# A change to a kernel

A Trainium2 kernel in Tile for eight cores. Each change is traced through the code before it is run; then its result is given, and at the end why.

## The inputs

From the reference program:

~~~python
kernel_name = 'mk_hybrid_d1_jaxref_r4_f88e99'
~~~

The reference program's inputs, by name, type and shape, before any split over the cores:

~~~text
L0_attn_a_x: bfloat16 [8, 1024, 256]
L0_attn_a_ln_w: bfloat16 [256]
L0_attn_a_ln_b: bfloat16 [256]
L0_attn_a_Wq: bfloat16 [256, 256]
L0_attn_a_Wk: bfloat16 [256, 256]
L0_attn_a_Wv: bfloat16 [256, 512]
L0_attn_a_Wg: bfloat16 [256, 512]
L0_attn_a_g_norm_w: bfloat16 [128]
L0_attn_a_Wo: bfloat16 [512, 256]
L0_attn_b_wq: bfloat16 [256, 256]
L0_attn_b_bq: bfloat16 [256]
L0_attn_b_wk: bfloat16 [256, 256]
L0_attn_b_bk: bfloat16 [256]
L0_attn_b_wv: bfloat16 [256, 256]
L0_attn_b_bv: bfloat16 [256]
L0_attn_b_wo: bfloat16 [256, 256]
L0_attn_b_bo: bfloat16 [256]
L0_attn_b_rel_bias: bfloat16 [32, 16]
L0_ffn_W_r: bfloat16 [256, 256]
L0_ffn_W_k: bfloat16 [256, 256]
L0_ffn_W_v: bfloat16 [256, 256]
L0_ffn_mu_r: bfloat16 [256]
L0_ffn_mu_k: bfloat16 [256]
~~~

## The kernel

This version passes the check below.

~~~python
import contextlib
import ml_dtypes
import numpy as np
import concourse.bass as bass
from concourse import mybir
from concourse.libnrt import PhysicalAddress
from concourse.replica_groups import (
    get_dma_mask_from_physical,
    logical_to_physical_core_id,
)
BF = mybir.dt.bfloat16
F32 = mybir.dt.float32
ACT = mybir.ActivationFunctionType
ALU = mybir.AluOpType
EPS = 1e-5
L_MIN, L_MAX = 1e-30, 1e30
T, D, NB = 1024, 256, 8
bf16 = ml_dtypes.bfloat16
def input_shard_spec():
    return {"L0_attn_a_x": (("core_a", "core_b", "hbm"), None, None)}
def _tables():
    p = np.arange(128)
    t = np.arange(T)
    d = p % 64
    inv = 1.0 / 10000.0 ** (np.arange(0, 64, 2, dtype=np.float64) / 64)
    ang = t[None, :] * inv[d % 32][:, None]
    sign = np.where(d < 32, -1.0, 1.0)[:, None]
    cos, sin = np.cos(ang), np.sin(ang) * sign
    cs = np.zeros((128, NB, 2, 4, 128))
    for s in range(4):
        pair = s % 2
        h = 2 * pair + p // 64
        g = np.log(1.0 - 2.0 ** (-5.0 - h))[:, None] * (t[None, :] + 1)
        w = np.exp(g) * 64**-0.5 if s < 2 else np.exp(-g)
        cs[:, :, 0, s, :] = (cos * w).reshape(128, NB, 128)
        cs[:, :, 1, s, :] = (sin * w).reshape(128, NB, 128)
    ident = np.eye(128)
    flip = np.eye(128)[::-1]
    causal = (p[None, :] >= p[:, None]).astype(np.float64)
    same = (p[:, None] // 32 == p[None, :] // 32) * (p[:, None] % 32 < 16).astype(np.float64)
    pick = same * (p[:, None] % 32 < 16) * (p[None, :] % 32 == 16)
    ones = np.ones((128, 1))
    n = np.arange(384) - 127
    bucket = np.where(
        n < 16,
        np.maximum(n, 0),
        np.minimum(
            31,
            16
            + (
                np.log(np.maximum(n, 1).astype(np.float32) / np.float32(16))
                / np.float32(np.log(128 / 16))
                * np.float32(16)
            ).astype(np.int32),
        ),
    )
    oneh = np.zeros((128, 384 + 128))
    oneh[bucket, np.arange(384)] += 1.0
    oneh[31, :384] -= 1.0
    oneh[0, 384:] += 1.0
    oneh[31, 384:] -= 1.0
    const = np.concatenate([ident, causal, flip, same, pick, oneh, ones, np.ones((128, 4))], axis=1)
    return cs.astype(bf16), const.astype(bf16)
def kernel(tc, ins, outs):
    nc = tc.nc
    v, g, a, pe, sp = nc.vector, nc.gpsimd, nc.scalar, nc.tensor, nc.sync
    out = outs[0]
    cs_np, const_np = _tables()
    cs_d = nc.inline_tensor(cs_np.reshape(128, -1), name="rope_tab")
    const_d = nc.inline_tensor(const_np, name="const_tab")
    NC_ = const_np.shape[1]
    kc_d = nc.dram_tensor("standin_scratch", [4, 128], BF)
    toep_d = nc.dram_tensor("toep_scratch", [16, 384], BF)
    blog_d = nc.dram_tensor("log_bias_scratch", [16, 384], F32)
    groups = [list(range(8))]
    with (
        tc.sbuf_pool(name="const", bufs=1) as cp,
        tc.sbuf_pool(name="state", bufs=1) as st,
        tc.sbuf_pool(name="ovl", bufs=1) as ov,
        tc.sbuf_pool(name="work", bufs=3) as wk,
        tc.sbuf_pool(name="probs", bufs=5) as pr,
        tc.psum_pool(name="pacc", bufs=1) as pacc,
    ):
        banks = contextlib.ExitStack()
        P = {
            "s": banks.enter_context(tc.psum_pool(name="psa", bufs=3)),
            "r": banks.enter_context(tc.psum_pool(name="pre", bufs=2)),
            "f": banks.enter_context(tc.psum_pool(name="pff", bufs=1)),
            "q": banks.enter_context(tc.psum_pool(name="pqq", bufs=1)),
        }
        x_all = st.tile([128, NB, D], BF, name="x_all")
        x_in = ins["L0_attn_a_x"][0].rearrange("(n p) d -> p n d", p=128)
        const = cp.tile([128, NC_], BF, name="const")
        cs = ov.tile([128, NB, 2, 4, 128], BF, name="cs", offset=16384)
        cs_src = cs_d[:].rearrange("p (n c s t) -> p n c s t", n=NB, c=2, s=4)
        def wload(name, kt, n, off=None):
            if off is None:
                t_ = cp.tile([128, kt, n], BF, name=name)
            else:
                t_ = ov.tile([128, kt, n], BF, name=name, offset=off)
            sp.dma_start(t_[:], ins[name].rearrange("(k p) n -> p k n", p=128))
            return t_
        vrow = ov.tile([16, 128], BF, name="vrow", offset=7168)
        brow = cp.tile([128, 4, 32], BF, name="brow")
        g.memset(brow[:], 0.0)
        relb = cp.tile([128, 16], BF, name="relb")
        g.memset(relb[:], 0.0)
        sp.dma_start(x_all[:, 0:2], x_in[:, 0:2])
        sp.dma_start(const[:, 0:256], const_d[:, 0:256])
        wq = wload("L0_attn_a_Wq", 2, 256)
        wk_ = wload("L0_attn_a_Wk", 2, 256)
        vecs = [("L0_attn_a_ln_w", 2), ("L0_attn_a_ln_b", 2), ("L0_ffn_mu_r", 2), ("L0_ffn_mu_k", 2), ("L0_attn_a_g_norm_w", 1)]
        row = 0
        for nm, k in vecs:
            sp.dma_start(vrow[row:row + k, :], ins[nm].rearrange("(k p) -> k p", p=128))
            row += k
        sp.dma_start(cs[:, 0], cs_src[:, 0])
        wv = wload("L0_attn_a_Wv", 2, 512)
        wg = wload("L0_attn_a_Wg", 2, 512)
        sp.dma_start(cs[:, 1], cs_src[:, 1])
        raw = {}
        def rload(i, nm):
            raw[nm] = wload(nm, 2, 256, off=1024 * i)
        sp.dma_start(const[:, 256:NC_], const_d[:, 256:NC_])
        sp.dma_start(relb[0:32, :], ins["L0_attn_b_rel_bias"][:, :])
        rload(0, "L0_ffn_W_r")
        rload(1, "L0_ffn_W_k")
        rload(2, "L0_ffn_W_v")
        wo_r = wload("L0_attn_a_Wo", 4, 256)
        rload(3, "L0_attn_b_wk")
        rload(4, "L0_attn_b_wq")
        for i, nm in enumerate(["L0_attn_b_bq", "L0_attn_b_bk"]):
            sp.dma_start(brow[4 * i:4 * i + 4, :, 0:16], ins[nm].rearrange("(g r i) -> g r i", g=4, r=4))
        sp.dma_start(brow[4:8, :, 16], const_d[4:8, 1153:1157])
        sp.dma_start(x_all[:, 2:8], x_in[:, 2:8])
        sp.dma_start(cs[:, 2:4], cs_src[:, 2:4])
        rload(5, "L0_attn_b_wv")
        bvb = cp.tile([128, 256], BF, name="bvb")
        bob = cp.tile([128, 256], BF, name="bob")
        sp.dma_start(bvb[:], ins["L0_attn_b_bv"][:].partition_broadcast(128))
        sp.dma_start(bob[:], ins["L0_attn_b_bo"][:].partition_broadcast(128))
        rload(6, "L0_attn_b_wo")
        sp.dma_start(cs[:, 4:8], cs_src[:, 4:8])
        ident = const[:, 0:128]
        causal = const[:, 128:256]
        flip = const[:, 256:384]
        same = const[:, 384:512]
        pick = const[:, 512:640]
        oneh = const[:, 640:1024]
        oneh0 = const[:, 1024:1152]
        onec = const[:, 1152:1153]
        wqr = cp.tile([128, 2, 256], BF, name="wqr")
        wkr = cp.tile([128, 2, 256], BF, name="wkr")
        for src, dst, cp_ in ((wq, wqr, a.copy), (wk_, wkr, g.tensor_copy)):
            sv = src[:].rearrange("p k (h e) -> p (k h) e", e=64)
            dv = dst[:].rearrange("p k (h e) -> p (k h) e", e=64)
            cp_(dv[:, :, 0:32], sv[:, :, 32:64])
            cp_(dv[:, :, 32:64], sv[:, :, 0:32])
        psw = pacc.tile([128, 16], BF, name="ps_vecs", tag="acc")
        pe.transpose(psw[:, 0:9], vrow[0:9, :], ident[0:9, 0:9])
        vf = cp.tile([128, 16], F32, name="vf")
        v.tensor_copy(vf[:, 0:9], psw[:, 0:9])
        lnwf, lnbf, gnwf = vf[:, 0:2], vf[:, 2:4], vf[:, 8:9]
        muf = vf[:, 4:8]
        nmuf = vf[:, 9:13]
        wo_s = wo_r
        bqk = cp.tile([128, 8], BF, name="bqk")
        def setup_scales():
            v.tensor_scalar(nmuf, muf, -1.0, 1.0, ALU.mult, ALU.add)
            v.tensor_scalar(wo_s[:], wo_r[:], gnwf, 0.5, ALU.mult, ALU.mult)
        def setup_bqk():
            ps = pacc.tile([128, 8], BF, name="ps_bqk", tag="acc")
            pe.transpose(ps[:], brow[0:8].rearrange("g r i -> g (r i)"), ident[0:8, 0:8])
            v.tensor_copy(bqk[:], ps[:])
        def wtrans(nm, key):
            ps = pacc.tile([128, 4, 128], BF, name="ps_tr", tag="acc")
            r_ = raw[nm]
            for kt in range(2):
                for dt_ in range(2):
                    pe.transpose(ps[:, kt * 2 + dt_, :], r_[:, dt_, kt * 128:kt * 128 + 128], ident)
            return ps
        def wplain(nm, scale=None):
            ps = wtrans(nm, nm)
            t_ = cp.tile([128, 2, 256], BF, name="T" + nm)
            src = ps[:].rearrange("p (k d) e -> p k (d e)", k=2)
            if scale is None:
                a.copy(t_[:], src)
            else:
                v.tensor_scalar(t_[:], src, scale, None, ALU.mult)
            return t_
        def wslot(nm):
            ps = wtrans(nm, nm)
            t_ = cp.tile([128, 2, 16, 32], BF, name="S" + nm)
            v.memset(t_[:].rearrange("p k h e -> p (k h e)").bitcast(F32), 0.0)
            a.copy(t_[:, :, :, 0:16], ps[:].rearrange("p (k d) (h e) -> p k (d h) e", k=2, e=16))
            return t_
        def setup_standin():
            sqw = wk.tile([128, 2, 512], BF, name="sqw", bufs=1)
            wf = W["bk"][:].rearrange("p k h e -> p k (h e)")
            a.activation(sqw[:], wf, ACT.Square)
            ps = pacc.tile([128, 4], F32, name="ps_kn", tag="acc")
            for gi in range(4):
                for kt in range(2):
                    pe.matmul(ps[:, gi:gi + 1], lhsT=sqw[:, kt, gi * 128:gi * 128 + 128], rhs=onec, start=(kt == 0), stop=(kt == 1))
            bsq = wk.tile([128, 4], F32, name="bsq", bufs=1)
            v.tensor_tensor(bsq[:], bqk[:, 4:8], bqk[:, 4:8], ALU.mult)
            nsq = wk.tile([128, 4], BF, name="nsq", bufs=1)
            v.tensor_tensor(nsq[:], ps[:], bsq[:], ALU.add)
            ps2 = pacc.tile([128, 4], F32, name="ps_kn2", tag="acc")
            pe.matmul(ps2[:], lhsT=same, rhs=nsq[:], start=True, stop=True)
            yield
            ks = wk.tile([128, 4], F32, name="ks", bufs=1)
            v.tensor_copy(ks[:], ps2[:])
            kr_ = wk.tile([128, 4], F32, name="krms", bufs=1)
            g.tensor_tensor(kr_[:], ks[:], phalf[:], ALU.pow)
            kb_ = wk.tile([128, 4], BF, name="krmsb", bufs=1)
            v.tensor_scalar(kb_[:], kr_[:], -2.3 / 3.19, None, ALU.mult)
            v.tensor_tensor(Wc[:], pick.unsqueeze(1).to_broadcast([128, 4, 128]), kb_[:].unsqueeze(2).to_broadcast([128, 4, 128]), ALU.mult)
            kcol = wk.tile([128, 4], BF, name="kcol", bufs=1)
            v.tensor_scalar(kcol[:], kr_[:], 1.15 / 3.19, None, ALU.mult)
            yield
            pst = pacc.tile([4, 128], BF, name="ps_kc", tag="acc")
            pe.transpose(pst[:], kcol[:], ident)
            krow = wk.tile([4, 128], BF, name="krow", bufs=1)
            v.tensor_copy(krow[:], pst[:])
            sp.dma_start(kc_d[:], krow[:])
            kbc = wk.tile([128, 16], BF, name="kbc", bufs=1)
            kcv = kc_d[:].rearrange("g (r i) -> (g r) i", i=32)[:, 0]
            sp.dma_start(kbc[:], kcv.partition_broadcast(128))
            wsum = wk.tile([128, 2, 16], F32, name="wsum", bufs=1)
            v.tensor_reduce(wsum[:], W["bq"][:, :, :, 0:16], axis=mybir.AxisListType.X, op=ALU.add)
            v.tensor_tensor(W["bq"][:, :, :, 16], wsum[:], kbc[:].unsqueeze(1).to_broadcast([128, 2, 16]), ALU.mult)
        def wshift(nm, m):
            ps = wtrans(nm, nm)
            ta = cp.tile([128, 2, 256], BF, name="A" + nm)
            tb_ = cp.tile([128, 2, 256], BF, name="B" + nm)
            src = ps[:].rearrange("p (k d) e -> p k (d e)", k=2)
            for kt in range(2):
                v.tensor_scalar(ta[:, kt], src[:, kt], muf[:, m * 2 + kt:m * 2 + kt + 1], None, ALU.mult)
                v.tensor_scalar(tb_[:, kt], src[:, kt], nmuf[:, m * 2 + kt:m * 2 + kt + 1], None, ALU.mult)
            return ta, tb_
        nhalf = cp.tile([128, 4], F32, name="nhalf")
        v.memset(nhalf[:], -0.5)
        phalf = cp.tile([128, 4], F32, name="phalf")
        v.memset(phalf[:], 0.5)
        Wc = cp.tile([128, 4, 128], BF, name="Wc")
        ET = cp.tile([128, 16, 2, 128], BF, name="ET")
        e0 = cp.tile([128, 16], BF, name="e0")
        blog0 = cp.tile([128, 16], F32, name="blog0")
        def setup_bias():
            psv = pacc.tile([16, 384], F32, name="ps_vec", tag="acc")
            pe.matmul(psv[:], lhsT=relb[:], rhs=oneh, start=True, stop=True)
            vec = wk.tile([16, 384], BF, name="vec", bufs=1)
            a.activation(vec[:], psv[:], ACT.Exp)
            sp.dma_start(toep_d[:], vec[:])
            vlog = wk.tile([16, 384], F32, name="vlog", bufs=1)
            a.copy(vlog[:], psv[:])
            sp.dma_start(blog_d[:], vlog[:])
            rev = ov.tile([128, 16, 256], BF, name="rev", offset=8192)
            td = toep_d[:]
            sp.dma_start(rev[:], bass.AP(tensor=td.tensor, offset=0, ap=[[1, 128], [384, 16], [1, 256]]))
            ps0 = pacc.tile([128, 16], F32, name="ps_e0", tag="acc")
            pe.matmul(ps0[:], lhsT=oneh0, rhs=relb[:], start=True, stop=True)
            a.activation(e0[:], ps0[:], ACT.Exp)
            v.tensor_copy(blog0[:], ps0[:])
            return rev
        def flip_bias_():
            rev = W["rev"]
            for i in range(8):
                psf = pacc.tile([128, 2, 2, 128], F32, name="ps_flip", tag="acc")
                pe.matmul(psf[:].rearrange("p a b c -> p (a b c)"), lhsT=flip, rhs=rev[:, 2 * i:2 * i + 2, :].rearrange("p a b -> p (a b)"), start=True, stop=True)
                for j in range(2):
                    a.copy(ET[:, 2 * i:2 * i + 2, j, :], psf[:, :, 1 - j, :])
                yield
        xlT = [st.tile([128, 2, 1 + T], BF, name=f"xlT{i}") for i in range(2)]
        for t_ in xlT:
            g.memset(t_[:, :, 0:1], 0.0)
        KT = st.tile([128, 4, T], BF, name="KT")
        Qc = st.tile([128, 4, T], BF, name="Qc")
        Qr = [st.tile([128, 16, 128], BF, name=f"Qr{i}") for i in range(2)]
        for i, t_ in enumerate(Qr):
            (v if i % 2 else g).memset(t_[:].rearrange("p h t -> p (h t)").bitcast(F32), 0.0)
        accS = st.tile([128, NB, 272], F32, name="accS")
        Vp = st.tile([128, NB, 16, 17], BF, name="Vp")
        Vf = st.tile([128, NB, 16, 17], BF, name="Vf")
        S32 = st.tile([128, 2, 128], F32, name="S32")
        Sb = [st.tile([128, 2, 128], BF, name=f"Sb{i}") for i in range(4)]
        qm = [st.tile([128, 2, 2, 128], BF, name=f"qm{i}") for i in range(4)]
        for t_ in qm:
            g.memset(t_[:], 0.0)
        g.memset(Vp[:, :, :, 16:17], 1.0)
        yout = st.tile([128, NB, D], BF, name="yout")
        def ln_stats(src):
            st6 = wk.tile([128, 6], F32, name="st6")
            mv = wk.tile([128, 2], F32, name="mv")
            v.bn_stats(st6[:], src)
            v.bn_aggr(mv[:], st6[:])
            return mv
        def norm_T(src, k, pool):
            st6 = wk.tile([128, 2, 6], F32, name="st6p")
            mv = wk.tile([128, 2, 2], F32, name="mvp")
            for i in range(k):
                v.bn_stats(st6[:, i], src[:, i])
            for i in range(k):
                v.bn_aggr(mv[:, i], st6[:, i])
            ve = wk.tile([128, 2], F32, name="vep")
            r_ = wk.tile([128, 2], F32, name="rrp")
            v.tensor_scalar(ve[:, 0:k], mv[:, 0:k, 1], EPS, None, ALU.add)
            g.tensor_tensor(r_[:, 0:k], ve[:, 0:k], nhalf[:, 0:k], ALU.pow)
            xn = wk.tile([128, 2, 256], BF, name="xn", bufs=2)
            ps = P[pool].tile([128, 2, 2, 128], BF, name="ps_nT", tag="ps")
            for i in range(k):
                v.tensor_scalar(xn[:, i], src[:, i], mv[:, i, 0:1], r_[:, i:i + 1], ALU.subtract, ALU.mult)
                for kt in range(2):
                    pe.transpose(ps[:, kt, i, :], xn[:, i, kt * 128:kt * 128 + 128], ident)
            return ps
        x2b = st.tile([128, NB, D], F32, name="x2b")
        shift = st.tile([128, NB], F32, name="shift")
        def retention(n, x1):
            xt = x_all[:, n, :]
            early = n < 4
            rp, tg_ = (P["s"], "s") if n < 2 else (P["r"], "ps")
            mv = ln_stats(xt)
            ve = wk.tile([128, 2], F32, name="ve2")
            rr = wk.tile([128, 2], F32, name="rr2")
            v.tensor_scalar(ve[:, 0:1], mv[:, 1:2], EPS, None, ALU.add)
            v.tensor_scalar(ve[:, 1:2], mv[:, 1:2], 1.0 + EPS, EPS * EPS, ALU.mult, ALU.add)
            g.tensor_tensor(rr[:], ve[:], nhalf[:, 0:2], ALU.pow)
            nn = wk.tile([128, 256], BF, name="nn")
            v.tensor_scalar(nn[:], xt, mv[:, 0:1], rr[:, 1:2], ALU.subtract, ALU.mult)
            psn = rp.tile([128, 2, 128], BF, name="ps_nn", tag=tg_)
            for kt in range(2):
                pe.transpose(psn[:, kt, :], nn[:, kt * 128:kt * 128 + 128], ident)
            r1 = wk.tile([128, 1], F32, name="r1")
            v.tensor_scalar(r1[:], rr[:, 0:1], 1.0, None, ALU.add)
            v.tensor_tensor(shift[:, n:n + 1], mv[:, 0:1], rr[:, 0:1], ALU.mult)
            nT = wk.tile([128, 2, 128], BF, name="nT", bufs=4)
            for kt in range(2):
                a.activation(nT[:, kt, :], psn[:, kt, :], ACT.Identity, bias=lnbf[:, kt:kt + 1], scale=lnwf[:, kt:kt + 1])
            yield
            psq = rp.tile([128, 4, 128], F32, name="ps_q", tag=tg_)[:]
            psr = rp.tile([128, 4, 128], F32, name="ps_r", tag=tg_)[:]
            for ps, w0, w1 in ((psq, wq, wk_), (psr, wqr, wkr)):
                for s in range(4):
                    w = w0 if s < 2 else w1
                    for kt in range(2):
                        pe.matmul(ps[:, s, :], lhsT=w[:, kt, (s % 2) * 128:(s % 2) * 128 + 128], rhs=nT[:, kt, :], start=(kt == 0), stop=(kt == 1))
            rcs = wk.tile([128, 2, 4, 128], BF, name="rcs", bufs=2)
            rc, rs = rcs[:, 0], rcs[:, 1]
            if early:
                a.copy(rc, psq)
                a.copy(rs, psr)
                v.tensor_tensor(rcs[:], rcs[:], cs[:, n], ALU.mult)
            else:
                v.tensor_tensor(rc[:], psq, cs[:, n, 0], ALU.mult)
                v.tensor_tensor(rs[:], psr, cs[:, n, 1], ALU.mult)
            kT = wk.tile([128, 2, 128], BF, name="kT", bufs=4)
            v.tensor_tensor(kT[:], rc[:, 2:4], rs[:, 2:4], ALU.add)
            qmt = qm[n % 4]
            v.tensor_tensor(qmt[0:64, :, 0, :], rc[0:64, 0:2], rs[0:64, 0:2], ALU.add)
            v.tensor_tensor(qmt[64:128, :, 1, :], rc[64:128, 0:2], rs[64:128, 0:2], ALU.add)
            yield
            psv = rp.tile([128, 512], F32, name="ps_v", tag=tg_)[:]
            psg = rp.tile([128, 512], F32, name="ps_g", tag=tg_)[:]
            for kt in range(2):
                pe.matmul(psv, lhsT=nT[:, kt, :], rhs=wv[:, kt, :], start=(kt == 0), stop=(kt == 1))
            vb = wk.tile([128, 512], BF, name="vb", bufs=4)
            a.copy(vb[:], psv)
            for kt in range(2):
                pe.matmul(psg, lhsT=nT[:, kt, :], rhs=wg[:, kt, :], start=(kt == 0), stop=(kt == 1))
            tg = wk.tile([128, 512], BF, name="tg", bufs=4)
            a.activation(tg[:], psg, ACT.Tanh, scale=0.5)
            sg = tg
            v.scalar_tensor_tensor(sg[:], tg[:], 1.0, psg, ALU.add, ALU.mult)
            yield
            if n < NB - 1:
                psk = rp.tile([128, 2, 128], BF, name="ps_k", tag=tg_)
                for pair in range(2):
                    pe.transpose(psk[:, pair, :], kT[:, pair, :], ident)
                kt_ = wk.tile([128, 2, 128], BF, name="ktok")
                v.tensor_copy(kt_[:], psk[:])
                psm = rp.tile([128, 2, 128], F32, name="ps_m", tag=tg_)
                for h_ in range(4):
                    o_ = 64 * (h_ % 2)
                    pe.matmul(psm[o_:o_ + 64, h_ // 2, :], lhsT=kt_[:, h_ // 2, o_:o_ + 64], rhs=vb[:, h_ * 128:h_ * 128 + 128], start=True, stop=True)
                if n == 0:
                    v.tensor_copy(S32[:], psm[:])
                else:
                    v.tensor_tensor(S32[:], psm[:], S32[:], ALU.add)
                a.copy(Sb[(n + 1) % 4][:], S32[:])
            yield
            psa = rp.tile([128, 4, 128], F32, name="ps_a", tag=tg_)
            for pair in range(2):
                pe.matmul(psa[:, 2 * pair:2 * pair + 2, :].rearrange("p a b -> p (a b)"), lhsT=kT[:, pair, :], rhs=qmt[:, pair].rearrange("p a b -> p (a b)"), start=True, stop=True)
            am = wk.tile([128, 4, 128], BF, name="am")
            v.tensor_tensor(am[:], psa[:], causal.unsqueeze(1).to_broadcast([128, 4, 128]), ALU.mult)
            pso = rp.tile([128, 4, 128], F32, name="ps_o", tag=tg_)
            for h_ in range(4):
                pe.matmul(pso[:, h_, :], lhsT=am[:, h_, :], rhs=vb[:, h_ * 128:h_ * 128 + 128], start=True, stop=(n == 0))
                if n > 0:
                    pe.matmul(pso[:, h_, :], lhsT=qmt[:, h_ // 2, h_ % 2, :], rhs=Sb[n % 4][:, h_ // 2, :], start=False, stop=True)
            yield
            ss = wk.tile([128, 4], F32, name="ss")
            sq = wk.tile([128, 512], BF, name="sq", bufs=1)
            for h_ in range(4):
                a.activation(sq[:, h_ * 128:h_ * 128 + 128], pso[:, h_, :], ACT.Square, scale=128.0**-0.5, accum_out=ss[:, h_:h_ + 1])
            sse = wk.tile([128, 4], F32, name="sse")
            ro = wk.tile([128, 4], F32, name="ro")
            v.tensor_scalar(sse[:], ss[:], EPS, None, ALU.add)
            g.tensor_tensor(ro[:], sse[:], nhalf[:], ALU.pow)
            og = wk.tile([128, 4, 128], BF, name="og")
            v.tensor_tensor(og[:].rearrange("p a b -> p (a b)"), pso[:].rearrange("p a b -> p (a b)"), sg[:], ALU.mult)
            ogn = og
            g.tensor_tensor(ogn[:], og[:], ro[:].unsqueeze(2).to_broadcast([128, 4, 128]), ALU.mult)
            yield
            pst = rp.tile([128, 4, 128], BF, name="ps_ot", tag=tg_)
            for h_ in range(4):
                pe.transpose(pst[:, h_, :], ogn[:, h_, :], ident)
            oT = wk.tile([128, 4, 128], BF, name="oT")
            (a.copy if early else v.tensor_copy)(oT[:], pst[:])
            yield
            psy = rp.tile([128, 256], F32, name="ps_y", tag=tg_)
            for h_ in range(4):
                pe.matmul(psy[:], lhsT=oT[:, h_, :], rhs=wo_s[:, h_, :], start=(h_ == 0), stop=(h_ == 3))
            v.scalar_tensor_tensor(x1, xt, r1[:, 0:1], psy[:], ALU.mult, ALU.add)
            yield
        def ffn(n, k, xin, which, dst):
            ps = norm_T(xin, k, "f")
            xT = xlT[which]
            lo = n * 128
            v.tensor_copy(xT[:, :, 1 + lo:1 + lo + k * 128].rearrange("p a (b t) -> p a b t", t=128), ps[:, :, 0:k])
            yield
            psr = P["f"].tile([128, 2, 256], F32, name="ps_r", tag="ps")
            for i in range(k):
                for j, (w, o_) in enumerate(((W["ra"], 1), (W["rb"], 0))):
                    for kt in range(2):
                        b0 = lo + o_ + i * 128
                        pe.matmul(psr[:, i], lhsT=xT[:, kt, b0:b0 + 128], rhs=w[:, kt, :], start=(j == 0 and kt == 0), stop=(j == 1 and kt == 1))
            tr = wk.tile([128, 2, 256], BF, name="tr", bufs=2)
            a.activation(tr[:, 0:k], psr[:, 0:k], ACT.Tanh, scale=0.5)
            yield
            psk = P["f"].tile([128, 2, 256], F32, name="ps_fk", tag="ps")
            kr = wk.tile([128, 2, 256], BF, name="kr", bufs=2)
            kw = k * 128
            for dt_ in range(2):
                for j, (w, o_) in enumerate(((W["ka"], 1), (W["kb"], 0))):
                    for kt in range(2):
                        pe.matmul(psk[:, dt_, 0:kw], lhsT=w[:, kt, dt_ * 128:dt_ * 128 + 128], rhs=xT[:, kt, lo + o_:lo + o_ + kw], start=(j == 0 and kt == 0), stop=(j == 1 and kt == 1))
            a.activation(kr[:, :, 0:kw], psk[:, :, 0:kw], ACT.Relu)
            v.tensor_tensor(kr[:, :, 0:kw], kr[:, :, 0:kw], kr[:, :, 0:kw], ALU.mult)
            yield
            psv = P["f"].tile([128, 2, 256], F32, name="ps_fv", tag="ps")
            for i in range(k):
                for dt_ in range(2):
                    pe.matmul(psv[:, i], lhsT=kr[:, dt_, i * 128:i * 128 + 128], rhs=W["vt"][:, dt_, :], start=(dt_ == 0), stop=(dt_ == 1))
            y = wk.tile([128, 2, 256], F32, name="y", bufs=1)
            for i in range(k):
                v.scalar_tensor_tensor(y[:, i], tr[:, i], 1.0, psv[:, i], ALU.add, ALU.mult)
                (g if k == 2 else v).tensor_tensor(dst[:, i], y[:, i], xin[:, i], ALU.add)
            yield
        def qkv(n, x2):
            ps = norm_T(x2[:], 2, "q")
            xT = wk.tile([128, 2, 256], BF, name="xbT", bufs=2)
            v.tensor_copy(xT[:], ps[:].rearrange("p a b t -> p a (b t)"))
            yield
            tok = slice(n * 128, n * 128 + 256)
            copy = a.copy if n < 4 else v.tensor_copy
            def bias(ps_, i, s, last):
                pe.matmul(ps_[:, s, :], lhsT=brow[:].rearrange("g r i -> g (r i)"), rhs=ident[:, i:i + 1].to_broadcast([128, 256]), start=False, stop=last, skip_group_check=True)
            def proj(ps_, w, half):
                for s in range(2):
                    sl = 2 * half + s
                    for kt in range(2):
                        pe.matmul(ps_[:, s, :], lhsT=w[:, kt, sl * 4:sl * 4 + 4, :].rearrange("p h e -> p (h e)"), rhs=xT[:, kt, :], start=(s == 0 and kt == 0), stop=False, skip_group_check=True)
            for half in range(2):
                h2 = slice(2 * half, 2 * half + 2)
                psk = P["q"].tile([128, 2, 256], F32, name="ps_bk", tag="ps")
                proj(psk, W["bk"], half)
                for s in range(2):
                    bias(psk, 4 + 2 * half + s, s, s == 1)
                copy(KT[:, h2, tok], psk[:])
                yield
                psq = P["q"].tile([128, 2, 256], F32, name="ps_bq", tag="ps")
                proj(psq, W["bq"], half)
                qa = wk.tile([128, 2, 256], BF, name="qa", bufs=2)
                a.activation(qa[:], psq[:], ACT.Relu)
                for s in range(2):
                    pe.matmul(psq[:, s, :], lhsT=Wc[:, 2 * half + s, :], rhs=qa[:, s, :], start=False, stop=False, skip_group_check=True)
                    bias(psq, 2 * half + s, s, s == 1)
                copy(Qc[:, h2, tok], psq[:])
                yield
            psv = P["q"].tile([128, 2, 256], F32, name="ps_bv", tag="ps")
            for i in range(2):
                for kt in range(2):
                    pe.matmul(psv[:, i], lhsT=xT[:, kt, i * 128:i * 128 + 128], rhs=W["bv"][:, kt, :], start=(kt == 0), stop=(kt == 1))
            for i in range(2):
                v.tensor_tensor(Vp[:, n + i, :, 0:16], psv[:, i].rearrange("p (h e) -> p h e", e=16), bvb[:].rearrange("p (h e) -> p h e", e=16), ALU.add)
                g.tensor_tensor(Vf[:, n + i], Vp[:, n + i], e0[:].unsqueeze(2).to_broadcast([128, 16, 17]), ALU.mult)
            yield
        nq = [0]
        def load_q(n):
            t_ = Qr[nq[0] % len(Qr)]
            nq[0] += 1
            tv = t_[:].rearrange("p (g r) t -> p g r t", r=4)
            for r in range(4):
                rs_ = slice(32 * r, 32 * r + 32)
                sp.dma_start(tv[rs_, :, r, :], Qc[rs_, :, n * 128:n * 128 + 128])
            return t_
        def wave(J):
            return [(q, [J] if q < 2 * J else list(range(J + 1))) for q in range(2 * J + 2)]
        def group(J, n, kps, hw):
            qt = load_q(n)
            todo = [(kp, hg) for kp in kps for hg in range(16 // hw)]
            acc = pacc.tile([128, 512], F32, name="acc")
            held = []
            def pv(kp, hg, p, first, last):
                for i in range(hw):
                    h_ = hw * hg + i
                    for k in range(2):
                        kb = 2 * kp + k
                        vv = Vf if kb > n else Vp
                        pe.matmul(acc[:, h_ * 17:h_ * 17 + 17], lhsT=p[:, i, k, :], rhs=vv[:, kb, h_, :], start=(first and i == 0 and k == 0), stop=(last and i == hw - 1 and k == 1), skip_group_check=True)
            for idx, (kp, hg) in enumerate(todo):
                s = P["s"].tile([128, hw, 2, 128], F32, name="s")
                for i in range(hw):
                    h_ = hw * hg + i
                    for k in range(2):
                        kb = 2 * kp + k
                        pe.matmul(s[:, i, k, :], lhsT=KT[:, h_ // 4, kb * 128:kb * 128 + 128], rhs=qt[:, h_, :], start=True, stop=True, skip_group_check=True)
                p = pr.tile([128, hw, 2, 128], BF, name="p")
                a.activation(p[:].rearrange("p a b c -> p (a b c)"), s[:].rearrange("p a b c -> p (a b c)"), ACT.Exp, scale=0.25)
                hs = slice(hw * hg, hw * hg + hw)
                if kp == n // 2 and n % 2 == 1:
                    v.tensor_tensor(p[:], p[:], ET[:, hs], ALU.mult)
                elif kp == n // 2:
                    v.tensor_tensor(p[:, :, 0, :], p[:, :, 0, :], ET[:, hs, 1, :], ALU.mult)
                elif n % 2 == 0 and kp == n // 2 - 1:
                    v.tensor_tensor(p[:, :, 1, :], p[:, :, 1, :], ET[:, hs, 0, :], ALU.mult)
                held.append((kp, hg, p, idx == 0))
                if len(held) > 2:
                    pv(*held.pop(0), False)
                yield
            while held:
                pv(*held.pop(0), not held)
            if n // 2 == J:
                v.tensor_copy(accS[:, n], acc[:, 0:272])
            else:
                v.tensor_tensor(accS[:, n], acc[:, 0:272], accS[:, n], ALU.add)
        def attn_out(n, x3):
            av = accS[:, n].rearrange("p (h e) -> p h e", e=17)
            rl = wk.tile([128, 16], F32, name="rl")
            v.reciprocal(rl[:], av[:, :, 16])
            an = wk.tile([128, 16, 16], BF, name="an")
            v.tensor_tensor(an[:], av[:, :, 0:16], rl[:].unsqueeze(2).to_broadcast([128, 16, 16]), ALU.mult)
            ps = P["f"].tile([128, 2, 128], BF, name="ps_aT", tag="ps")
            anf = an[:].rearrange("p h e -> p (h e)")
            for kt in range(2):
                pe.transpose(ps[:, kt, :], anf[:, kt * 128:kt * 128 + 128], ident)
            yield
            aT = wk.tile([128, 2, 128], BF, name="aT")
            v.tensor_copy(aT[:], ps[:])
            psy = P["f"].tile([128, 256], F32, name="ps_ay", tag="ps")
            for kt in range(2):
                pe.matmul(psy[:], lhsT=aT[:, kt, :], rhs=W["bo"][:, kt, :], start=(kt == 0), stop=(kt == 1))
            v.scalar_tensor_tensor(x3, psy[:], shift[:, n:n + 1], x2b[:, n, :], ALU.subtract, ALU.add)
            yield
        W = {}
        def prepare():
            setup_scales()
            W["rev"] = setup_bias()
            yield
            W["ra"], W["rb"] = wshift("L0_ffn_W_r", 0)
            yield
            W["ka"], W["kb"] = wshift("L0_ffn_W_k", 1)
            yield
            W["vt"] = wplain("L0_ffn_W_v", 0.5)
            yield
        def prepare2():
            W["bq"] = wslot("L0_attn_b_wq")
            yield
            W["bk"] = wslot("L0_attn_b_wk")
            setup_bqk()
            yield
            yield from setup_standin()
            W["bv"] = wplain("L0_attn_b_wv")
            yield
            W["bo"] = wplain("L0_attn_b_wo")
            yield
        x1s = {}
        def pair_tile(J, what):
            if (J, what) not in x1s:
                x1s[J, what] = wk.tile([128, 2, 256], F32, name=what, bufs=2, tag="x1" if what == "x3" else what)
            return x1s[J, what]
        def layer1(n):
            yield from retention(n, pair_tile(n // 2, "x1")[:, n % 2])
        def layer2(J):
            n = 2 * J
            x2 = pair_tile(J, "x2")[:]
            yield from ffn(n, 2, pair_tile(J, "x1")[:], 0, x2)
            g.tensor_tensor(x2b[:, n:n + 2, :], x2, bob[:].unsqueeze(1).to_broadcast([128, 2, 256]), ALU.add)
            yield
        def lockstep(x_, y_, lag):
            for _ in range(lag):
                next(x_, None)
                yield
            live = [x_, y_]
            while live:
                for f in list(live):
                    if next(f, live) is live:
                        live.remove(f)
                    yield
        def first(J):
            return lockstep(layer1(2 * J), layer1(2 * J + 1), 2)
        def attention(J):
            for q, kps in wave(J):
                yield from group(J, q, kps, 2)
        def tail(n):
            x3 = pair_tile(n // 2, "x3")
            yield from attn_out(n, x3[:, n % 2])
            if n >= 6:
                yield from ffn(n, 1, x3[:, n % 2:n % 2 + 1], 1, yout[:, n:n + 1, :])
            elif n % 2:
                yield from ffn(n - 1, 2, x3[:], 1, yout[:, n - 1:n + 1, :])
        def together(main, back, per):
            due = 0.0
            for _ in main:
                due += per
                while due >= 1.0:
                    due -= 1.0
                    next(back, None)
            for _ in back:
                pass
        def emit(streams, ahead):
            end, at = {}, [0.0] * len(streams)
            while any(streams):
                best = None
                for i, st_ in enumerate(streams):
                    if st_ and all(d in end for d in st_[0][1]):
                        t_ = max([at[i]] + [end[d] for d in st_[0][1]])
                        if best is None or t_ - ahead[i] < best[0]:
                            best = (t_ - ahead[i], i, t_)
                _, i, t_ = best
                name, _, gen, cost = streams[i][0]
                if next(gen, streams) is streams:
                    end[name] = t_
                    at[i] = t_
                    streams[i].pop(0)
                else:
                    at[i] = t_ + cost
        def delayed(gen, steps):
            for _ in range(steps):
                yield
            yield from gen
        pairs = range(4)
        emit([
            [("R%d" % J, [], first(J), 1.0) for J in (0, 2)],
            [("R1", [], delayed(first(1), 9), 1.0), ("R3", [], first(3), 1.0)],
            [("p1", [], prepare(), 3.0), ("p2", [], prepare2(), 0.5), ("x", ["R0"], flip_bias_(), 1.0)],
            [("F%d" % J, ["R%d" % J, "p1"], layer2(J), 1.7) for J in pairs],
            [("Q%d" % J, ["F%d" % J, "p2"], qkv(2 * J, pair_tile(J, "x2")), 2.2) for J in pairs],
            [("A%d" % J, ["Q%d" % J, "x"], attention(J), 0.5) for J in range(3)],
        ], [0.0, 0.0, 0.0, 4.0, 4.0, -4.0])
        banks.close()
        P["s"] = banks.enter_context(tc.psum_pool(name="psc", bufs=3))
        P["f"] = banks.enter_context(tc.psum_pool(name="ptl", bufs=1))
        recv = ov.tile([128, 8, NB, D], BF, name="recv", offset=0)
        PIECES = [(0, 2), (2, 4), (4, 6), (6, 7), (7, 8)]
        out_v = out.rearrange("b (n p) d -> p b n d", p=128)
        both = [mybir.EngineType.Pool, mybir.EngineType.SP]
        def send(cc, i):
            n0, n1 = PIECES[i]
            sp.dma_start(out_v[:, 0, n0:n1], yout[:, n0:n1, :])
            for arm in tc.SwitchCoreId(both, n=128):
                rank = arm.logical % 8
                if rank == 0:
                    cc.wait_entry_barrier(synchronizes=[recv[:]])
                else:
                    dst_phys = logical_to_physical_core_id(arm.logical - rank, arm.node_id_4)
                    pa = PhysicalAddress.from_phys(dst_phys)
                    cc.remote_dma(recv[:, rank, n0:n1, :], yout[:, n0:n1, :], remote_sem=cc.sems[i], pid=pa.pnc, routing_id=pa.rid, dma_engine_mask=get_dma_mask_from_physical(arm.pa.phys, dst_phys))
        def collect(cc, i):
            n0, n1 = PIECES[i]
            for arm in tc.SwitchCoreId(both, n=128):
                if arm.logical % 8 == 0:
                    total = 0
                    for r in range(1, 8):
                        src_phys = logical_to_physical_core_id(arm.logical + r, arm.node_id_4)
                        total += bin(get_dma_mask_from_physical(src_phys, arm.pa.phys)).count("1")
                    cc.wait_inc(cc.sems[i], total, acquire=[recv[:, :, n0:n1, :]])
                    for n in range(n0, n1):
                        sp.dma_start(out_v[:, 1:8, n], recv[:, 1:8, n, :])
        fine_here = st.tile([128, 16], BF, name="fine_here")
        fine_all = st.tile([128, 8, 16], BF, name="fine_all")
        verdict = st.tile([128, 1], mybir.dt.int32, name="verdict")
        def judge():
            lv = accS[:].rearrange("p n (h e) -> p n h e", e=17)[:, :, :, 16]
            ok = wk.tile([128, NB, 16], F32, name="ok", bufs=1)
            v.tensor_scalar(ok[:], lv, L_MIN, None, ALU.is_ge)
            v.scalar_tensor_tensor(ok[:], lv, L_MAX, ok[:], ALU.is_le, ALU.mult)
            okr = wk.tile([128, 1], BF, name="okr", bufs=1)
            v.tensor_reduce(okr[:], ok[:], axis=mybir.AxisListType.XY, op=ALU.min)
            ps = P["f"].tile([128, 1], F32, name="ps_ok", tag="ps")
            pe.matmul(ps[:], lhsT=onec.to_broadcast([128, 128]), rhs=okr[:], start=True, stop=True)
            v.tensor_copy(fine_here[:], ps[:].to_broadcast([128, 16]))
        with tc.collective(replica_groups=groups, shared_outs=[recv[:], fine_all[:]], sems=len(PIECES) + 1) as cc:
            def ending(n):
                yield from tail(n)
                done = [i for i, (n0, n1) in enumerate(PIECES) if n1 == n + 1]
                for i in done:
                    send(cc, i)
                    if i:
                        collect(cc, i - 1)
            back = iter(())
            for q, kps in wave(3):
                together(group(3, q, kps, 4), back, 2.0 if len(kps) == 1 else 0.6)
                back = ending(q)
            judge()
            told = cc.remote_dma_broadcast_einops(fine_all[:], fine_here[:], remote_sem=cc.sems[len(PIECES)], repeat="R p f -> S p R f")
            for _ in back:
                pass
            collect(cc, len(PIECES) - 1)
            cc.wait_inc(cc.sems[len(PIECES)], told, acquire=[fine_all[:]])
        low = wk.tile([128, 1], F32, name="low", bufs=1)
        v.tensor_reduce(low[:], fine_all[:], axis=mybir.AxisListType.XY, op=ALU.min)
        v.tensor_scalar(verdict[:], low[:], 127.5, None, ALU.is_ge)
        fine = nc.values_load(verdict[0:1, 0:1], min_val=0, max_val=1)
        banks.close()
        def exact(n, sp_, tp_, ap_):
            qt = load_q(n)
            bt = blog_d[:]
            for h_ in range(16):
                ps = sp_.tile([128, T], F32, name="ps_x")
                for i in range(2):
                    pe.matmul(ps[:, 512 * i:512 * i + 512], lhsT=qt[:, h_, :], rhs=KT[:, h_ // 4, 512 * i:512 * i + 512], start=True, stop=True)
                log_b = pr.tile([128, 2, 128], F32, name="log_b", tag="p")
                for j in range(2):
                    sp.dma_start(log_b[:, j, :], bass.AP(tensor=bt.tensor, offset=384 * h_ + 127 + 128 * (1 - j), ap=[[1, 128], [-1, 128]]))
                sc, ms = [], ex.tile([128, 3], F32, name="ms")
                for i in range(2):
                    c_ = pr.tile([128, 4, 128], F32, name="sc", tag="p")
                    sc.append(c_)
                    for b in range(4):
                        kb = 4 * i + b
                        src = ps[:, 128 * kb:128 * kb + 128]
                        if kb in (n - 1, n):
                            v.scalar_tensor_tensor(c_[:, b, :], src, 0.25, log_b[:, kb - n + 1, :], ALU.mult, ALU.add)
                        elif kb < n:
                            v.tensor_scalar(c_[:, b, :], src, 0.25, None, ALU.mult)
                        else:
                            v.tensor_scalar(c_[:, b, :], src, 0.25, blog0[:, h_:h_ + 1], ALU.mult, ALU.add)
                    v.tensor_reduce(ms[:, i:i + 1], c_[:], axis=mybir.AxisListType.XY, op=ALU.max)
                v.tensor_tensor(ms[:, 2:3], ms[:, 0:1], ms[:, 1:2], ALU.max)
                v.tensor_scalar(ms[:, 2:3], ms[:, 2:3], -1.0, None, ALU.mult)
                p = pr.tile([128, NB, 128], BF, name="px", tag="p")
                for i in range(2):
                    a.activation(p[:, 4 * i:4 * i + 4, :], sc[i][:], ACT.Exp, bias=ms[:, 2:3])
                pt = tp_.tile([128, NB, 128], BF, name="ps_xt")
                for kb in range(NB):
                    pe.transpose(pt[:, kb, :], p[:, kb, :], ident)
                pT = pr.tile([128, NB, 128], BF, name="pT", tag="p")
                v.tensor_copy(pT[:], pt[:])
                acc = ap_.tile([128, 17], F32, name="ps_xa")
                for kb in range(NB):
                    pe.matmul(acc[:], lhsT=pT[:, kb, :], rhs=Vp[:, kb, h_, :], start=(kb == 0), stop=(kb == NB - 1))
                v.tensor_copy(accS[:, n, h_ * 17:h_ * 17 + 17], acc[:])
        for J in range(NB // 2):
            x1s.pop((J, "x3"))
        with tc.If(fine < 1):
            with (
                tc.sbuf_pool(name="exact", bufs=1) as ex,
                tc.psum_pool(name="px", bufs=1) as sp_,
                tc.psum_pool(name="pxt", bufs=1) as tp_,
                tc.psum_pool(name="pxa", bufs=1) as ap_,
                tc.psum_pool(name="pxf", bufs=1) as pf_,
            ):
                P["f"] = pf_
                with tc.collective(replica_groups=groups, shared_outs=[recv[:]], sems=len(PIECES)) as cc:
                    for n in range(NB):
                        exact(n, sp_, tp_, ap_)
                        for _ in tail(n):
                            pass
                    for i in range(len(PIECES)):
                        send(cc, i)
                        collect(cc, i)
~~~

## The check

Each version is built for the chip and then run in the instruction-level simulator with its race detector on. The run must end, and the outputs must be finite and agree with the reference within bounds. A version can fail by a data race, a semaphore race, a deadlock, NaN or inf, wrong values, a read of memory that it has not written, or a refusal by the build. The simulator fills memory that was never written with NaN and refuses most reads of bytes that still belong to an earlier tile. Tile gives a tile its slot at its first write; tiles of one tag take their slots in the order in which the code first writes them, while other ready work may be reordered; a deadlock over slots is found when the kernel is built. The race detector takes semaphore waits and drains, with what follows from them, as order. Queue order serves between TensorE's matmuls and transposes, except in the row-tile case below; on another engine it does not order a compute instruction's write after an earlier compute instruction's read, whatever the distance. It also counts as data races, when nothing orders them, two engines on one PSUM bank and 32-partition quadrant, reads included; two matmuls from different row tiles of one tiling mode into one bank and quadrant; and two Pool instructions in which different Q7 cores both read or both write the same 16 partitions, the cores being counted from each operand's start partition. A wait on an engine's compute instruction covers its earlier compute instructions. Most reads of SBUF or PSUM bytes last written under another tensor's name are refused, padding included.

## Change 1, to the kernel above

~~~diff
--- before.py
+++ after.py
@@ -654,12 +654,12 @@
         pairs = range(4)
         emit([
             [("R%d" % J, [], first(J), 1.0) for J in (0, 2)],
-            [("R1", [], delayed(first(1), 9), 1.0), ("R3", [], first(3), 1.0)],
+            [("R1", [], delayed(first(1), 16), 1.0), ("R3", [], first(3), 1.0)],
             [("p1", [], prepare(), 3.0), ("p2", [], prepare2(), 0.5), ("x", ["R0"], flip_bias_(), 1.0)],
             [("F%d" % J, ["R%d" % J, "p1"], layer2(J), 1.7) for J in pairs],
             [("Q%d" % J, ["F%d" % J, "p2"], qkv(2 * J, pair_tile(J, "x2")), 2.2) for J in pairs],
             [("A%d" % J, ["Q%d" % J, "x"], attention(J), 0.5) for J in range(3)],
-        ], [0.0, 0.0, 0.0, 4.0, 4.0, -4.0])
+        ], [0.0, -4.0, 0.0, 12.0, 12.0, 0.0])
         banks.close()
         P["s"] = banks.enter_context(tc.psum_pool(name="psc", bufs=3))
         P["f"] = banks.enter_context(tc.psum_pool(name="ptl", bufs=1))
~~~

### Trace

1. The diff has two places, both in the arguments of `emit`.
 - `delayed(first(1), 9)` becomes `delayed(first(1), 16)`. This moves when retention for blocks 2 and 3 is emitted. It touches `S32`, `Sb`, `qm`, the `x1` tag and pool "r".
 - `ahead` goes from `[0, 0, 0, 4, 4, -4]` to `[0, -4, 0, 12, 12, 0]`. This shifts the keys of stream 1 (R1, R3), stream 3 (F), stream 4 (Q) and stream 5 (A).
 - No shape, semaphore, bank or operand is altered.

2. Lengths come first. `retention` has 8 yields; the ninth `next` exhausts it. `lockstep(..., 2)` makes 2 lag steps, then alternates, with a yield even on the exhausting call. Steps are x1 x2 x3 y1 x4 y2 x5 y3 x6 y4 x7 y5 x8 y6 xend y7 y8 yend, 18 in all. Segment 4 of the even block (state update) is step 5 and its segment 5 (state read) is step 7. For the odd block these are steps 10 and 12.

3. What orders R0, R1, R2 and R3? Their dependency lists are `[]`. `emit` picks the least `t_ - ahead[i]`, and the streams' own clocks advance by `cost` 1.0, so only the keys order stream 0 against stream 1. Tile derives its dependencies from the order in which the code issues accesses, so the emission order is the meaning of `S32` and `Sb`.

4. Old keys. R0 step j has key j-1; R2 step j has 17+j, since R0 ends at 18. R1 step j has 8+j; R3 follows at 26+j. State updates: block 0 at 4, block 1 at 9, block 2 at 13, block 3 at 18, block 4 at 22, block 5 at 27, block 6 at 31, block 7 would be at 36 (skipped by `n < NB - 1`). The sequence is ascending, which agrees with a passing kernel.

5. New keys. Stream 1 spends 16 delay steps and then R1 step j starts at time 15+j, with key 15+j+4 = 19+j. R2 is unchanged at 17+j. Updates: block 0 at 4, block 1 at 9, block 4 at 22, block 2 at 24, block 5 at 27, block 3 at 29. Could another stream hold stream 0 back? A stream with unmet dependencies is skipped by `all(d in end ...)`, and R2 has none, so the merge of streams 0 and 1 is by key alone.

6. Which `Sb` does each use? `a.copy(Sb[(n + 1) % 4][:], S32[:])` writes Sb[1] for block 0, Sb[2] for block 1, Sb[3] for block 2, Sb[0] for block 3, Sb[1] for block 4. Block 4 in segment 5 runs `pe.matmul(pso..., rhs=Sb[n % 4][:, h_ // 2, :], start=False, stop=True)` with n % 4 = 0. That is R2 step 7, key 24. The only earlier candidate writer of Sb[0] is block 3, at R1 step 10, key 29.

7. Does anything fill Sb[0] beforehand? `Sb = [st.tile(...) for i in range(4)]` allocates only. The loop `for t_ in qm: g.memset(t_[:], 0.0)` clears `qm`, not `Sb`. So the matmul of block 4 reads a tile that no instruction has written. Because the read is traced first, block 3's later copy becomes a write after that read and cannot supply the data.

8. Other effects on the state. `S32` at block 4 holds blocks 0, 1 and 4 without 2 and 3. Block 2 then adds to a sum already holding block 4, so Sb[3] for block 3 is also wrong. These would be finite wrong values, but the unwritten read is met with them.

9. Slots: does the new interleave deadlock? Tag `x1` has 2 buffers, first written in the order J = 0, 2, 1. x1[1] waits for F0 to release x1[0]. F0 becomes eligible when R0 ends and has key 18-12 = 6, so it is emitted before x1[2] or x1[1] is written. Pool "r" has 2 slots; `pso` is held from segment 5 to 6. R2's is emitted at 24 and read at 26, and R1's comes at 26 after it on the tie (the lower stream index wins). One slot stays usable, and `ps_q` can be drained before `ps_r` is written. No cycle shows here.

10. F, Q and A still carry `"R%d"`, `"p1"`, `"p2"`, `"x"`, so earlier keys cannot pass their writers. F1 follows F0 in one stream, which keeps the `xlT` carry column in order.

11. Weighing: the read of Sb[0] by block 4 before any write is fixed by the emission order, on every schedule. The simulator holds NaN there, and the read of never-written memory is met first; NaN downstream or the disordered `S32` sum would come after. The forecast is a failure by reading unwritten memory.

Verdict before the run: it reads memory that it has not written, or goes out of bounds (chance of passing: 3 in 100).

### Result

The version read memory that it had not written, or went out of bounds.

~~~text
concourse.bass_interp.WorkerFailure: Worker process crashed during simulation: 1 (exit code 1), 2 (exit code 1), 3 (exit code 1), 4 (exit code 1), 5 (exit code 1), 6 (exit code 1), 7 (exit code 1), 8 (exit code 1)
Worker 1 raised RuntimeError: Attempt to read data for sbuf tensor Sb0_210 (id: 46) accessed memory that's uninitialized
(The other workers' errors are in this exception's `raised`, and on stderr.)
~~~

## Trying a fix

Steps 5 to 7 of the trace found this: `Sb0_210` is `Sb[0]`, read by block 4 before block 3's copy. The repair moves R2 behind the later R1; making R2 merely depend on R1 would leave block 6's update (42) before block 5's (43).

~~~diff
--- before.py
+++ after.py
@@ -654,5 +654,5 @@
         pairs = range(4)
         emit([
-            [("R%d" % J, [], first(J), 1.0) for J in (0, 2)],
+            [("R0", [], first(0), 1.0), ("R2", [], delayed(first(2), 11), 1.0)],
             [("R1", [], delayed(first(1), 16), 1.0), ("R3", [], first(3), 1.0)],
             [("p1", [], prepare(), 3.0), ("p2", [], prepare2(), 0.5), ("x", ["R0"], flip_bias_(), 1.0)],
~~~

R1, R2 and R3 step j get keys 19+j, 28+j and 37+j, nine apart as in the passing kernel. Updates fall at 4, 9, 24, 29, 33, 38, 42, and `Sb[0]` is written at 29 and read at 35. F0 is emitted at 18 and F1 at 38, before x1[2] at 43 and x1[3] at 52, so the two `x1` slots are released in time. A slot deadlock among the shifted F, Q and A steps remains a small risk. Chance of passing: 88 in 100.

The patched version passed the check.

The pass confirms that the keys 19+j, 28+j and 37+j restore block order for `S32` and `Sb`, and that no slot deadlock follows; the patched version was not run on a chip. Two keys in the forecast were 2 too high: the `x1` write is in segment 8 of `retention`, step 13 for the even block, so x1[2] is first written at 41 and x1[3] at 50, still after F0 at 18 and F1 at 38. It cures the fault and keeps both changed lines. It gives up R2's earlier start, and the order still rests on keys alone. A loop inside `retention`, before the state update, that yields until the previous block's update has been emitted would enforce the order of the updates directly.

## Why change 1 failed

The rule is in the code: `emit` picks the smallest `t_ - ahead[i]`, and R0 to R3 have empty dependency lists, so any order between the two streams comes from the keys. In the kernel before the change, block 3's update came at 18, ahead of block 4's update at 22 and read at 24; only the timing protected it.

A chip would be harmed (not run): `Sb[0]` would hold leftovers, and `S32` would lack blocks 2 and 3 when block 4 adds to it.

The trace in hindsight. Steps 6 and 7 decided it, and both hold: the sole earlier candidate writer of `Sb[0]` comes at key 29, the read at 24, and no memset touches `Sb`. Recounted: 18 lockstep steps, the even block's update at 5 and read at 7, the odd block's at 10 and 12.

Step 8's second fault, the disordered `S32` sum, is real by the code though masked by the first; the patched version does not have it. Step 9's slot doubt is settled as far as the build: the failing version reached the simulator, so no slot deadlock was found in it.

To carry over. When a change moves generators in a priority-driven emitter, list the emission keys of each loop-carried write and read across streams, since order kept only by timing, with no listed dependency, can invert.
